# A change to a kernel

A Trainium2 kernel in raw Bass. Each change is traced through the code before it is run; then its result is given, and at the end why.

## The inputs

From the reference program:

~~~python
kernel_name = 'mk_flamingo_gated_d2_seqx_r4_ec4d10'
~~~

The reference program's inputs, by name, type and shape:

~~~text
x: float32 [4, 1024, 256]
ctx_1024: float32 [4, 77, 256]
mask_BxSxS2_bk0: bool [4, 1024, 77]
mask_1x1xSxS2_bk0: bool [1, 1, 1024, 77]
g_xattn: float32 [2]
g_ffn: float32 [2]
L0_xattn_Wq: float32 [256, 256]
L0_xattn_Wk: float32 [256, 256]
L0_xattn_Wv: float32 [256, 256]
L0_ffn_A: float32 [6, 100, 16]
L0_ffn_B: float32 [6, 16, 256]
L0_ffn_w_gate: float32 [256, 6]
L0_ffn_wt_w: float32 [256, 256]
L0_ffn_wt_b: float32 [256]
L0_ffn_wd_w: float32 [256, 256]
L0_ffn_wd_b: float32 [256]
L0_ffn_scale: float32 [1]
L1_xattn_Wv: float32 [16, 16]
L1_xattn_Wk: float32 [16, 16]
L1_xattn_Wq: float32 [16, 16]
L1_xattn_Wo: float32 [256, 256]
L1_xattn_bo: float32 [256]
L1_ffn_g_info: float32 [12, 2, 256]
L1_ffn_W_qkv: float32 [256, 768]
L1_ffn_W_proj: float32 [256, 256]
L1_ffn_b_proj: float32 [256]
~~~

## The kernel

This version passes the check below. Parts that the changes do not touch are left out, as marked.

~~~python
from contextlib import ExitStack
import numpy as np
import concourse.bass as bass
from concourse import mybir
F32 = mybir.dt.float32
BF16 = mybir.dt.bfloat16
U8 = mybir.dt.uint8
ALU = mybir.AluOpType
ACT = mybir.ActivationFunctionType
AX = mybir.AxisListType.X
B, S, C = 4, 1024, 256
KX = 77
H, D = 16, 16
E, L, R = 6, 100, 16
REG = 5
P = 128
T = B * S
NT = T // P
NC = T // 512
TB = S // P
UNITS = B * 4
# ... lines 22 to 27 left out
def build_program(nc, ins, out):
    ctx = ExitStack()
    with ctx:
# ... lines 31 to 34 left out
        X = sb("X", [P, NT, C])
# ... lines 36 to 45 left out
        identF = sb("identF", [P, P])
# ... lines 47 to 50 left out
        def bank(i, n=1):
            return ps[:, 512 * i:512 * (i + n)]
        W = sb("W", [P, 4608])
# ... lines 54 to 81 left out
        blk = sb("blk", [P, 8])
# ... lines 83 to 228 left out
            return HALVES.get(m)
        def score_bank1(n):
            return bank(4 + n % 3)
# ... lines 232 to 238 stand in the diff
        V2 = R3[:, :].rearrange("p (u k n) -> p u k n", u=UNITS, k=TB)
        OT2 = R1[:, :].rearrange("p (j b t) -> p j b t", j=2, b=B)
        PB2 = R5[:, 0:3072].bitcast(BF16).rearrange("p (u a j n) -> p u a j n", u=2, a=3, j=2)
# ... lines 242 to 247 left out
        VST = [R5[:, 1024 * n:1024 * n + 1024].rearrange("p (k j d) -> p k j d", k=TB, j=4) for n in range(2)]
# ... lines 249 to 253 left out
        KM = [R4[:, 2048:3072].bitcast(BF16).rearrange("p (j n) -> p j n", j=4),
              KM1[:, :].rearrange("p (j n) -> p j n", j=4)]
        PR = W[:, 0:4096].rearrange("p (u j n) -> p u j n", u=2, j=4)
# ... lines 257 to 267 stand in the diff
        sm2 = sb("sm2", [P, 936])
        qgc = sm2[:, 0:2]
        qg2 = sm2[:, 2:4]
        qgn = sm2[:, 4:6]
        blk32 = sm2[:, 840:872]
        qgb = sm2[:, 872:936].rearrange("p (j g) -> p j g", j=2)
        sums = W[:, 3840:4352]
        BBm = sm2[:, 24:152]
        Rfull = sm2[:, 152:192].rearrange("p (g r) -> p g r", g=8)
        Rsel = sm2[:, 192:197]
        rmask = sm2[:, 200:208]
# ... lines 279 to 285 stand in the diff
        mm2 = sm2[:, 472:474]
        mmr = sm2[0:2, 474:475]
        mmd = sm2[0:2, 476:478]
        ones2 = sm2[0:2, 480:608]
        mmb = sm2[:, 608:610]
        rng = sm2[:, 610:611]
        rrg = sm2[:, 611:612]
        clsT = sm2[:, 612:676].bitcast(BF16)
        onesb = sm2[0:1, 676:708].bitcast(BF16)
        rmx = sm2[:, 708:712]
        rnm = sm2[:, 712:716]
        rden = sm2[:, 716:720]
# ... lines 298 to 304 left out
        s_c2 = sem("class_constants")
        s_qp = sem("qkv_product")
# ... lines 307 to 313 left out
        s_krs = sem("k_residue")
        s_vf = sem("v_copied")
        s_ql = sem("q_part_l")
        s_kl = sem("k_part_l")
        s_qw = [sem(f"q_parts_written{n}") for n in range(2)]
        s_kw2 = [sem(f"k_parts_written{n}") for n in range(2)]
        s_qrr = sem("register_queries_kept")
# ... lines 321 to 329 left out
        s_crl = sem("register_key_row_loaded")
        s_rq = sem("register_scores")
        s_rm = sem("register_chain")
        s_rex = sem("register_probs")
        s_rpt = sem("register_probs_transposed")
        s_rpc = sem("register_probs_copied")
        s_rv = sem("register_values")
        s_rk = sem("register_masked")
        s_rsm = sem("register_summed")
        s_rgn = sem("register_kept")
# ... lines 340 to 351 left out
        s_od2 = [sem(f"out2_sorted{n}") for n in range(2)]
        s_dd2 = [sem(f"out2_factors_moved{n}") for n in range(2)]
        s_nd2 = sem("out2_divided")
        s_vst = sem("values_staged")
        s_vpre = sem("value_stage_preset")
        s_rc2 = sem("reciprocals")
        s_avg = sem("registers_averaged")
        s_out = sem("output_written")
        CLS_DONE = 23
        STACK2_DMAS = 14
# ... lines 362 to 375 stand in the diff
            add_tiles(2)
            PROLOGUE.append(("register transposes", b))
            add_tiles(2)
            PROLOGUE.append(("register values", b))
# ... lines 380 to 385 stand in the diff
        PLAN = [[("tile", n)] for n in range(32)]
        PLAN[2].insert(0, ("rows", 1))
        PLAN[18].insert(0, ("rows", 0))
        PLAN_LAST = [[] for _ in range(32)]
        PLAN_LAST[2].append(("rows", 1))
        PAIRS0 = 33
        TURNS = sum(len(x) for x in PLAN)
        SMALL = [("rows", 1), ("rows", 0)]
        def small_turn(u, what, arg):
            return 2 * u + SMALL.index((what, arg))
        USERS = [("score", n) for n in range(4 * SHIFT)]
        for u in range(UNITS):
            last = u + 1 == UNITS
# ... lines 399 to 415 left out
        def _(sp):
# ... lines 417 to 426 left out
            for i, n in enumerate(("g_xattn", "g_ffn")):
                sp.dma_start(graw[:, 2 * i:2 * i + 2],
                             ins[n].rearrange("(a n) -> a n", a=1).to_broadcast([P, 2])).then_inc(s_g, 16)
# ... lines 430 to 439 left out
            sp.dma_start(fscale, ins["scale"].rearrange("(a n) -> a n", a=1).to_broadcast([P, 1])).then_inc(s_wf, 16)
            sp.dma_start(wo1[:, :, :], ins["wo1T"].rearrange("(j p) n -> p j n", p=P)).then_inc(s_w1, 16)
            sp.dma_start(wproj[:, :, :], ins["wproj"].rearrange("(j p) n -> p j n", p=P)).then_inc(s_w1, 16)
            sp.dma_start(bo1[:, :], ins["bo1"].rearrange("(a n) -> a n", a=1).to_broadcast([P, C])).then_inc(s_w1, 16)
            sp.dma_start(bp2[:, :], ins["bproj"].rearrange("(a n) -> a n", a=1).to_broadcast([P, C])).then_inc(s_w1, 16)
# ... lines 445 to 483 left out
            def write_qk(dst, c, filled, written):
                rows = slice(C * (c // 2), C * (c // 2) + C)
                t = slice(512 * (c % 2), 512 * (c % 2) + 512)
                sp.wait_ge(filled, c + 1)
                for a in range(3):
                    sp.dma_start(dst[a, rows, t].rearrange("(j p) n -> p j n", p=P),
                                 PB2[:, c % 2, a]).then_inc(written[c % 2], 16)
# ... lines 491 to 498 left out
            def load_class_rows(u, j):
                for dst, k in ((QST[j], 0), (KST[j], 2)):
                    sp.dma_start(dst[NEG_ROW:POS_ROW + 1],
                                 CRu[k:k + 2].rearrange("k u t -> u k t")[u].unsqueeze(1)
                                 .to_broadcast([2, 4, S])).then_inc(s_stk[j], 16)
# ... lines 504 to 517 left out
            def load_max_class_rows(u, j):
                src = CRu.rearrange("k u t -> u k t")[u]
                for t in range(2):
                    v = slice(64 * t + CLS_ROW, 64 * t + MROWS)
                    for g in range(2):
                        sp.dma_start(QMP[j][g][v].rearrange("p (j n) -> p j n", j=2),
                                     src[0:2].unsqueeze(1).to_broadcast([2, 2, S])).then_inc(s_mst[j], 16)
                    sp.dma_start(KM[j][v], src[2:4, 512 * t:512 * t + 512].unsqueeze(1)
                                 .to_broadcast([2, 4, 512])).then_inc(s_mst[j], 16)
# ... lines 527 to 531 left out
            for n in range(2):
                sp.wait_ge(s_qw[n], 48 * (NC // 2))
                sp.wait_ge(s_kw2[n], 48)
            sp.wait_ge(s_sim, NC)
            load_max_parts(0, 0)
            for c in range(3, 6):
                write_qk(KP, c, s_kl, s_kw2)
            sp.wait_ge(s_sc2, CLS_DONE)
            for k in (2, 0, 1, 3):
                for b in range(B):
                    row = TB * (B * k + b)
# ... lines 543 to 552 stand in the diff
            sp.wait_ge(s_qp, 3 * NC)
            for n in range(2):
                sp.wait_ge(s_kw2[n], 48 * (NC // 2))
            load_parts(0, 0)
            load_max_stacks(1, 1)
            def store_row(j, half, filled, n, stored):
# ... lines 559 to 561 left out
                sp.dma_start(QST[j][MAX_ROW:MAX_ROW + 1, :, 512 * half:512 * half + 512],
                             MR[half].rearrange("(h q) n -> h (q n)", h=4).unsqueeze(0)).then_inc(s_row[half], 16)
# ... lines 564 to 568 left out
            load_class_rows(1, 1)
            def sort_out(u, half):
# ... lines 571 to 594 stand in the diff
                sp.dma_start(out[c // 2].rearrange("(i p) c -> p i c", p=P)[:, 4 * (c % 2):4 * (c % 2) + 4, :],
                             X[:, 4 * c:4 * c + 4, :]).then_inc(s_out, 16)
            def body_sp(u, j, last=False, load=True):
# ... lines 598 to 611 stand in the diff
                    load_stacks(u + 2, j)
# ... lines 613 to 619 stand in the diff
        @block.gpsimd
        def _(pool):
            pool.memset(identF[:, :], 0.0).then_inc(s_const, 1)
            pool.memset(blk[:, :], 1.0).then_inc(s_const, 1)
# ... lines 624 to 626 left out
            pool.affine_select(out=identF[:, :], in_=identF[:, :], compare_op=ALU.not_equal, fill=1.0,
                               base=0, pattern=[[-1, P]], channel_multiplier=1).then_inc(s_const, 1)
            pool.wait_ge(s_const, 5)
            pool.tensor_copy(identB[:, :], identF[:, :]).then_inc(s_const, 1)
# ... lines 631 to 635 left out
            def ln_rstd(k, batches=range(B)):
                for b in batches:
                    v = slice(TB * b, TB * b + TB)
                    pool.wait_ge(s_ag, B * k + b + 1)
                    pool.tensor_scalar(rstd[:, v], mv[:, v, 1], LN_EPS, None, ALU.add).then_inc(s_rs, 1)
# ... lines 641 to 673 left out
            def max_rows1(m):
# ... lines 675 to 677 left out
                pool.tensor_copy(Xs[m // 2 % 3][SR:SR1, :, 512 * (m % 2):512 * (m % 2) + 512],
                                 mrow1[:, m % 2].unsqueeze(1).to_broadcast([4, 4, 512])).then_inc(s_mrc, 1)
# ... lines 680 to 684 left out
            for m in range(2 * UNITS):
# ... lines 686 to 689 left out
                if m in (20, 23, 26, 29):
# ... lines 691 to 693 left out
                    pool.tensor_tensor(xs, xs, bo1[:, :].unsqueeze(1).to_broadcast([P, TB, C]), ALU.add).then_inc(s_xb, 1)
                    pool.wait_ge(s_xb, b + 1)
            pool.memset(Rfull, 0.0).then_inc(s_c2, 1)
            pool.memset(regm, 0.0).then_inc(s_c2, 1)
            pool.memset(ones2, 1.0).then_inc(s_c2, 1)
            pool.memset(onesb, 1.0).then_inc(s_c2, 1)
            pool.wait_ge(s_c2, 4)
            for q in range(2):
                v = Rfull[64 * q:64 * q + 64]
                pool.affine_select(out=v, in_=v, compare_op=ALU.not_equal, fill=1.0, base=0,
                                   pattern=[[-REG, 8], [-1, REG]], channel_multiplier=1).then_inc(s_c2, 1)
                pool.wait_ge(s_c2, 5 + q)
            for b in range(B):
                pool.memset(regm[0:REG, TB * b:TB * b + 1], 1.0).then_inc(s_c2, 1)
# ... lines 708 to 717 left out
            for c in range(NC):
                pool.wait_ge(s_km, c + 1)
                pool.tensor_tensor(PB2[:, c % 2, 2], resK, PB2[:, c % 2, 1], ALU.subtract).then_inc(s_kl, 1)
            for n in range(2):
                pool.wait_ge(s_kw2[n], 48 * (NC // 2))
# ... lines 723 to 727 left out
            pool.wait_ge(s_vf, NC)
            def stage_values(u, j):
                pool.tensor_copy(VST[j][:, :, :, 0:D].unsqueeze(1),
                                 V2[:, bass.ds(u, 1)].rearrange("p u k (j d) -> p u k j d", j=4)).then_inc(s_vst, 1)
            for j in range(2):
                stage_values(j, j)
            pool.wait_ge(s_vst, 2)
            pool.wait_ge(s_qp, 3 * NC)
# ... lines 736 to 738 left out
            pool.wait_ge(s_gb, 2)
            pool.wait_ge(s_xn, 4 * NC)
# ... lines 741 to 762 stand in the diff
            act.activation(gates[:, :], graw, ACT.Tanh).then_inc(s_gt, 1)
            for n, (dst, i, rows, cols) in enumerate(
# ... lines 765 to 767 left out
                act.copy(dst, bank(i)[0:rows, 0:cols]).then_inc(s_ksc, 1)
# ... lines 769 to 887 left out
            for c in range(NC):
# ... lines 889 to 891 left out
                act.wait_ge(s_qp, c + 1)
# ... lines 893 to 903 left out
            for c in range(NC):
                act.wait_ge(s_qp, NC + 2 * c + 1)
                if c >= 2:
                    act.wait_ge(s_kw2[c % 2], 48 * (c // 2))
# ... lines 908 to 912 left out
                act.wait_ge(s_krs, c + 1)
                act.copy(PB2[:, c % 2, 1], resK).then_inc(s_km, 1)
# ... lines 915 to 920 stand in the diff
                    act.wait_ge(s_rpt, b)
                act.activation(Pn, bank(4, 2), ACT.Exp, bias=rnm[:, b:b + 1], scale=0.25,
                               accum_out=rden[:, b:b + 1]).then_inc(s_rex, 1)
                act.wait_ge(s_rpt, b + 1)
                if b >= 1:
                    act.wait_ge(s_rv, b)
                act.copy(PnT, bank(6, 2).rearrange("p (k n) -> p k n", k=TB)).then_inc(s_rpc, 1)
            act.wait_ge(s_rv, B)
# ... lines 929 to 935 left out
                    act.activation(PR[:, s % 2, h, :], third_bank("score", 64 * u + n), ACT.Exp,
                                   scale=0.25).then_inc(s_sfree, 1)
# ... lines 938 to 944 stand in the diff
                    def between():
                        if s in (0, 8):
# ... lines 947 to 949 left out
                    elif not last:
# ... lines 951 to 959 left out
        def _(pe):
# ... lines 961 to 1277 left out
            def projection(o, kind, c):
# ... lines 1279 to 1283 left out
                mm.then_inc(s_qp, 1)
            def value_projection(c):
                for i in range(4):
                    for j in range(2):
                        mm = pe.matmul(bank(6 + i // 2)[:, C * (i % 2):C * (i % 2) + C],
# ... lines 1289 to 1294 stand in the diff
            pe.wait_ge(s_qc, 7)
            for c in range(NC):
# ... lines 1297 to 1308 left out
            for c in range(NC):
                if c >= 2:
                    pe.wait_ge(s_krs, c - 1)
                else:
# ... lines 1313 to 1318 stand in the diff
                    pe.wait_ge(s_qr, NC)
                else:
                    pe.wait_ge(s_vf, c)
# ... lines 1322 to 1324 left out
                if c == 3:
                    pe.wait_ge(s_sc2, 9)
                    pe.transpose(bank(0)[0:2, 0:P], mm2, identF[:, :]).then_inc(s_cp, 1)
                if c == 4:
                    pe.wait_ge(s_sc2, 11)
                    pe.matmul(bank(1)[:, 0:2], ones2, mmd, start=True, stop=True).then_inc(s_cp, 1)
                if c == 5:
# ... lines 1332 to 1369 stand in the diff
                return bank(2 * ((p + 1) % 2), 2)
            def take_third(what, n):
# ... lines 1372 to 1384 left out
            def max_rows(o, half):
                pe.transpose(o[0:16, 0:P], MX[:, half].rearrange("p j q -> p (j q)"), identF[:, :]).then_inc(s_turn, 1)
# ... lines 1387 to 1404 left out
            def body_pe(u, j, loads, last=False):
                jn = 1 - j
                p = PAIRS0 + 32 * u
                def turns(entries):
                    for what, arg in entries:
                        if what == "tile":
                            max_tile(p + arg, arg, jn)
                        else:
                            o = take_third("small", small_turn(u, what, arg))
                            pe.wait_ge(s_tfree, p + 16 * (1 - arg))
# ... lines 1415 to 1418 left out
                for n, s in enumerate(ORDER):
# ... lines 1420 to 1431 left out
                    else:
                        if s == 1:
                            pe.wait_ge(s_vst, u + 2)
# ... lines 1435 to 1438 left out
                    if last:
                        project2(n)
                if last:
                    values2(u, 15, j)
            def project2(i):
                c, q = i // 4, i % 4
                n = NC + c
                if i == 0:
                    pe.wait_ge(s_tfree, PAIRS0 + 32 * (UNITS - 1))
# ... lines 1448 to 1453 stand in the diff
                for j in range(2):
                    mm = pe.matmul(o, OT2[:, j, c // 2, 512 * (c % 2) + P * q:512 * (c % 2) + P * q + P],
                                   wproj[:, j, :], start=(q % 2 == 0 and j == 0), stop=(j == 1),
                                   skip_group_check=True)
# ... lines 1458 to 1464 stand in the diff
                    register_scores(arg)
                elif what == "register transposes":
                    register_transposes(arg)
                elif what == "register values":
                    register_values(arg)
                elif what == "register sum":
# ... lines 1471 to 1476 stand in the diff
                    else:
                        o = take_pair(n)
                        pe.wait_ge(s_tfree, n)
                        max_rows(o, arg)
# ... lines 1481 to 1484 left out
            pe.wait_ge(s_rgn, B)
# ... lines 1486 to 1489 left out
            pe.wait_ge(s_vst, 1)
# ... lines 1491 to 1497 left out
        def _(dve):
# ... lines 1499 to 1530 left out
            def maximum0(b):
                sc = bank(4 + 2 * (b % 2), 2)[0:KX, :]
                dve.wait_ge(s_s0, b + 1)
                dve.copy_predicated(sc, M0[:, b, :], masked.to_broadcast([KX, S])).then_inc(s_nb0, 1)
                dve.wait_ge(s_nb0, 3 * b + 1)
                dve.tensor_reduce(mx0[:, b:b + 1], sc, AX, ALU.max).then_inc(s_nb0, 1)
# ... lines 1537 to 1544 left out
            def xattn0_batch(b):
# ... lines 1546 to 1550 left out
                for g in range(4):
                    dve.wait_ge(s_o0, 4 * b + g + 1)
                    xs = X[:, TB * b + 2 * g:TB * b + 2 * g + 2, :]
                    dve.tensor_tensor(xs, bank(g).rearrange("p (i c) -> p i c", i=2), xs, ALU.add).then_inc(s_x1, 1)
# ... lines 1555 to 1557 left out
            def gated_ln(c):
                dve.wait_ge(s_xn, NC + c + 1)
                xs = X[:, 4 * c:4 * c + 4, :]
                dve.scalar_tensor_tensor(xs, ln_chunk_buf(c), gates[:, 2:3], xs, ALU.mult, ALU.add).then_inc(s_xg, 1)
# ... lines 1562 to 1566 left out
            for i in range(3):
                dve.tensor_tensor(bd[:, i, :].rearrange("p (g d) -> p g d", g=8),
                                  w16[:, i, :].unsqueeze(1).to_broadcast([P, 8, 16]),
                                  blk[:, :].unsqueeze(2).to_broadcast([P, 8, 16]), ALU.mult).then_inc(s_bd, 1)
# ... lines 1571 to 1573 left out
            dve.tensor_reduce(gmx, G, AX, ALU.max).then_inc(s_gc, 1)
            dve.wait_ge(s_gc, 1)
            dve.tensor_tensor(eq6, G, gmx.unsqueeze(2).to_broadcast([P, NT, E]), ALU.is_equal).then_inc(s_gc, 1)
            dve.wait_ge(s_gc, 2)
            dve.tensor_tensor(eq6, eq6, wtie.unsqueeze(1).to_broadcast([P, NT, E]), ALU.mult).then_inc(s_gc, 1)
            dve.wait_ge(s_gc, 3)
            dve.tensor_reduce(gm2, eq6, AX, ALU.max).then_inc(s_gc, 1)
            dve.wait_ge(s_gc, 4)
            dve.tensor_tensor(eq6, eq6, gm2.unsqueeze(2).to_broadcast([P, NT, E]), ALU.is_equal).then_inc(s_gc, 1)
            dve.wait_ge(s_gc, 5)
            dve.tensor_copy(OH96[:, :, 0:NB16].rearrange("p i (e r) -> p i e r", e=E),
                            eq6.unsqueeze(3).to_broadcast([P, NT, E, R])).then_inc(s_gc, 1)
# ... lines 1586 to 1599 left out
            def attn_sum(c):
                v = slice(4 * c, 4 * c + 4)
                dve.wait_ge(s_ae, c + 1)
                dve.tensor_reduce(asum[:, v, :], attn[:, v, :], AX, ALU.add).then_inc(s_as, 1)
                dve.wait_ge(s_as, c + 1)
                dve.reciprocal(arec[:, v, :], asum[:, v, :]).then_inc(s_ar, 1)
            for c in range(NC):
# ... lines 1607 to 1609 left out
                dve.tensor_reduce(amx[:, v, :], lg, AX, ALU.max, negate=True).then_inc(s_am, 1)
# ... lines 1611 to 1617 left out
            def replace_zeros(c):
# ... lines 1619 to 1625 left out
                dve.tensor_tensor(v, v, z, ALU.add).then_inc(s_z2, 1)
# ... lines 1627 to 1654 left out
            dve.tensor_scalar(mb1, M1u, -1.0, BIG, ALU.add, ALU.mult).then_inc(s_mk1, 1)
            dve.tensor_copy(I4.rearrange("p (j n) -> p j n", j=4),
                            identB[0:KX, 0:KX].unsqueeze(1).to_broadcast([KX, 4, KX])).then_inc(s_mk1, 1)
# ... lines 1658 to 1678 left out
            def normalise1(m):
# ... lines 1680 to 1688 left out
                dve.tensor_tensor(dst.rearrange("p q (j d) -> p q j d", j=4), O[:, :, :, 0:D],
                                  rc1.unsqueeze(3).to_broadcast([P, 4, 4, D]), ALU.mult).then_inc(s_on, 1)
# ... lines 1691 to 1702 left out
            dve.tensor_copy(blk32[:, 0:8], blk[:, :]).then_inc(s_bd, 1)
# ... lines 1704 to 1706 left out
            dve.tensor_copy(BBm.rearrange("p (g d) -> p g d", g=8),
                            blk[:, :].unsqueeze(2).to_broadcast([P, 8, 16])).then_inc(s_qc, 1)
# ... lines 1709 to 1712 left out
            def x3_batch(b):
                for c in (2 * b, 2 * b + 1):
# ... lines 1715 to 1717 left out
                    dve.scalar_tensor_tensor(xs, bank(4 + 2 * (c % 2), 2).rearrange("p (i n) -> p i n", i=4),
                                             gates[:, 1:2], xs, ALU.mult, ALU.add).then_inc(s_x3, 1)
# ... lines 1720 to 1747 left out
            for c in range(NC):
# ... lines 1749 to 1752 left out
                if c % 2 == 0:
                    dve.tensor_copy(QR[:, :, c // 2, :], q[:, :, 0:REG]).then_inc(s_qrr, 1)
# ... lines 1755 to 1772 left out
            def class_chain(c):
                if c == 0:
                    keep_sums(NC - 2)
                    keep_sums(NC - 1)
                    dve.wait_ge(s_c2, 6 + B)
# ... lines 1778 to 1793 left out
                if c == 4:
                    dve.wait_ge(s_cp, 2)
                    link(dve.tensor_copy(mmb, bank(1)[:, 0:2]))
                    link(dve.tensor_tensor(rng, mmb[:, 0:1], mmb[:, 1:2], ALU.add))
                    link(dve.reciprocal(rrg, rng))
                    link(dve.tensor_scalar(simc, simc, mmb[:, 1:2], rrg, ALU.add, ALU.mult))
                    link(dve.tensor_scalar(tmp32, simc, 0.9, None, ALU.is_gt))
                    link(dve.tensor_scalar(simr, regm, -1.0, 1.0, ALU.mult, ALU.add))
                    link(dve.tensor_tensor(tmp32, tmp32, simr, ALU.mult))
                    link(dve.tensor_tensor(cls[:, 1, :], tmp32, regm, ALU.add))
                    link(dve.tensor_scalar(cls[:, 0, :], cls[:, 1, :], -1.0, 1.0, ALU.mult, ALU.add))
                    link(dve.tensor_scalar(cls[:, 2, :], tmp32, -BIG, None, ALU.mult))
                    link(dve.tensor_scalar(cls[:, 3, :], cls[:, 0, :], -BIG, None, ALU.mult))
# ... lines 1807 to 1812 stand in the diff
                dve.tensor_copy(KT[:, :, 512 * c:512 * c + 512], k)
                if c >= 1:
                    dve.wait_ge(s_kl, c)
# ... lines 1816 to 1821 stand in the diff
                b, t = c // 2, 4 * (c % 2)
                for g in range(4):
                    vv = dve.tensor_copy(V2[:, 4 * b + g, t:t + 4, :],
# ... lines 1825 to 1847 stand in the diff
                dve.wait_ge(s_rc2, b + 1)
                dve.wait_ge(s_rv, b + 1)
                if b >= 1:
                    dve.wait_ge(s_rsm, b)
                for j in range(2):
                    v = slice(64 * j, 64 * j + 64)
                    dve.scalar_tensor_tensor(omk[v, j].rearrange("p (g d) -> p g d", g=8),
                                             bank(6)[v, 0:P].rearrange("p (g d) -> p g d", g=8), rrd[v, b:b + 1],
                                             rmask[v].unsqueeze(2).to_broadcast([64, 8, D]), ALU.mult,
                                             ALU.mult).then_inc(s_rk, 1)
            def register_kept(b):
                dve.wait_ge(s_rsm, b + 1)
                dve.tensor_scalar(regT[:, :, b, :], bank(7)[:, 0:2 * REG].rearrange("p (j r) -> p j r", j=2), 0.5,
                                  None, ALU.mult).then_inc(s_rgn, 1)
            def turn_wait(n):
                dve.wait_ge(s_turn, n + 1)
            def reduce_tile(n, p, a):
                half, q, h = a // 16, a // 4 % 4, a % 4
                turn_wait(n)
                dve.tensor_reduce(MX[:, half, h, q:q + 1], bank(2 * ((p + 1) % 2), 2), AX, ALU.max).then_inc(s_tfree, 1)
# ... lines 1868 to 1875 stand in the diff
                if what == "register scores":
                    register_maximum(arg)
                elif what == "register values":
                    register_masked(arg)
                elif what == "register sum":
                    register_kept(arg)
                elif what == "tile":
                    reduce_tile(n, n, arg)
                    n += 1
                elif what == "rows":
                    dve.wait_ge(s_rq, B)
                    rows_turn(n, bank(2 * ((n + 1) % 2)), arg, s_tfree)
                    n += 1
            for i in range(LEAD):
                reduce_tile(n + i, n + i, 32 - LEAD + i)
            def body_dve(u, last=False):
# ... lines 1892 to 1901 stand in the diff
                    n += 1
            def average_registers(batches):
                for j in range(2):
                    o = OT2[:, j, batches, 0:REG]
                    dve.scalar_tensor_tensor(o, o, 0.5, regT[:, j, batches, :], ALU.mult, ALU.add).then_inc(s_avg, 1)
            def x4_chunk(c):
                dve.wait_ge(s_wo, NC + c + 1)
                dve.wait_ge(s_xb, B + c // 2 + 1)
                xs = X[:, 4 * c:4 * c + 4, :]
                dve.scalar_tensor_tensor(xs, bank(2 * (c % 2), 2).rearrange("p (i n) -> p i n", i=4),
# ... lines 1912 to 1930 stand in the diff
    import concourse.bacc as _bacc
    from concourse import mybir as _mybir
# ... lines 1933 to 1973 left out
~~~

## The check

Each version is built for the chip and then run in the instruction-level simulator with its race detector on. The run must end, and the outputs must be finite and agree with the reference within bounds. A version can fail by a data race, a semaphore race, a deadlock, NaN or inf, wrong values, a read of memory that it has not written, or a refusal by the build. The simulator fills memory that was never written with NaN and refuses most reads of bytes that still belong to an earlier tile. The race detector takes semaphore waits and drains, with what follows from them, as order. Queue order serves between TensorE's matmuls and transposes, except in the row-tile case below; on another engine it does not order a compute instruction's write after an earlier compute instruction's read, whatever the distance. It also counts as data races, when nothing orders them, two engines on one PSUM bank and 32-partition quadrant, reads included; two matmuls from different row tiles of one tiling mode into one bank and quadrant; and two Pool instructions in which different Q7 cores both read or both write the same 16 partitions, the cores being counted from each operand's start partition. A wait on an engine's compute instruction covers its earlier compute instructions. Most reads of SBUF or PSUM bytes last written under another tensor's name are refused, padding included.

## Change 1, to the kernel above

~~~diff
--- before.py
+++ after.py
@@ -232,7 +232,8 @@
         QP = nc.dram_tensor("q_parts", (3, B * C, S), BF16).ap()
         KP = nc.dram_tensor("k_parts", (3, B * C, S), BF16).ap()
         MR = nc.dram_tensor("max_rows", (2, 16, P), BF16).ap()
-        DR = nc.dram_tensor("sum_factors", (2, 4 * 512), F32).ap()
+        DN = nc.dram_tensor("sum_rows", (2, 2, 8, 512), F32).ap()
+        DR = nc.dram_tensor("sum_factors", (2, 2, 8, 512), F32).ap()
         CR = nc.dram_tensor("class_rows", (4, B, 4, S), BF16).ap()
         XNT3 = R2[:, :].rearrange("p (j t) -> p j t", j=2)
         KT = R1[:, :].rearrange("p (j t) -> p j t", j=2)
@@ -257,11 +258,12 @@
         XNf = XN[:, :, :, :].rearrange("p u i c -> p (u i c)")
         Oe2 = XNf[:, 0:1024].rearrange("p (u n) -> p u n", u=2)
         Den2 = [W[:, 4096:4608], XNf[:, 1152:1664]]
+        Rd2 = XNf[:, 1664:1728].rearrange("p (u n) -> p u n", u=2)
         mro = XNf[0:16, 1024:1152].bitcast(BF16).rearrange("p (u n) -> p u n", u=2)
         crow = XNf[0:1, 0:2048].bitcast(BF16)
         Pn = W[:, 0:1024]
         PnT = W[:, 1024:2048].rearrange("p (k n) -> p k n", k=TB)
-        Qbd = W[:, 2048:2560].rearrange("p (b j n) -> p b j n", b=B, j=2)
+        Qbd = W[:, 2816:3328].rearrange("p (b j n) -> p b j n", b=B, j=2)
         omk = W[:, 2560:2816].rearrange("p (j n) -> p j n", j=2)
         rn2 = W[:, 2816:3328]
         dt2 = W[:, 3328:3840]
@@ -279,7 +281,6 @@
         regm = sm2[:, 208:240]
         QR = sm2[:, 240:280].rearrange("p (j b r) -> p j b r", j=2, b=B)
         regT = QR
-        Rd2 = sm2[:, 760:792].rearrange("p (u n) -> p u n", u=2)
         simc = sm2[:, 280:312]
         cls = sm2[:, 312:440].rearrange("p (k i) -> p k i", k=4)
         tmp32 = sm2[:, 440:472]
@@ -362,14 +363,13 @@
         QM_ORDER, KM_ORDER, CLS_ROW, MROWS = (0, 0, 1), (0, 1, 0), 48, 50
         MSTACK_DMAS = (12 + 3 * 2 + 4 + 2)
         LEAD = 6
-        PROLOGUE, left = [("register scores", 0)], list(range(32 - LEAD))
+        PROLOGUE, left = [], list(range(32 - LEAD))
         def add_tiles(n):
             for a in left[:n]:
                 PROLOGUE.append(("tile", a))
                 if a == 15:
                     PROLOGUE.append(("rows", 0))
             del left[:n]
-        add_tiles(2)
         for b in range(B):
             if b + 1 < B:
                 PROLOGUE.append(("register scores", b + 1))
@@ -380,6 +380,7 @@
             add_tiles(1)
             PROLOGUE.append(("register sum", b))
             add_tiles(1)
+        add_tiles(2)
         assert not left
         SHIFT = 2
         ORDER = [(n + SHIFT) % 16 for n in range(16)]
@@ -543,10 +544,10 @@
                     sp.dma_start(CR[k, b].rearrange("g (i n) -> i g n", n=P),
                                  clsT[row:row + TB].unsqueeze(1).to_broadcast([TB, 4, P])
                                  ).then_inc(s_clw if k != 2 else s_clw2, 16)
-            write_qk(KP, 6, s_kl, s_kw2)
             sp.wait_ge(s_clw2, 16 * B)
             sp.dma_start(crow.rearrange("p (b t) -> p b t", b=B),
                          CR[2, :, 0, :].unsqueeze(0)).then_inc(s_crl, 16)
+            write_qk(KP, 6, s_kl, s_kw2)
             sp.wait_ge(s_clw, 16 * 3 * B)
             load_max_class_rows(0, 0)
             write_qk(KP, 7, s_kl, s_kw2)
@@ -571,24 +572,24 @@
                 b, rows, j = u // 4, 64 * (u % 2), u // 2 % 2
                 sp.wait_ge(s_oe2, 2 * u + half + 2)
                 for h in range(4):
-                    sp.dma_start(Rd2[32 * h:32 * h + 32, half, :],
-                                 Oe2[32 * h + 16:32 * h + 17, half, :].rearrange("p (a n) -> p a n", a=32)
-                                 ).then_inc(s_od2[half], 16)
-                for h in range(4):
                     v = slice(rows + 16 * h, rows + 16 * h + 16)
                     sp.dma_start(OT2[v, j, b, 512 * half:512 * half + 512],
                                  Oe2[32 * h:32 * h + 16, half, :]).then_inc(s_od2[half], 16)
-            def spread_factors(u, half):
-                rows = 64 * (u % 2)
-                sp.wait_ge(s_rc2, B + 2 * u + half + 1)
-                if u >= 1:
-                    sp.wait_ge(s_dd2[half], 32 * u)
-                sp.dma_start(DR[half].rearrange("(p n) -> p n", p=P), Rd2[:, half, :]).then_inc(s_dd2[half], 16)
-                sp.wait_ge(s_dd2[half], 32 * u + 16)
-                if u >= 2:
-                    sp.wait_ge(s_nd2, 2 * (u - 2) + half + 1)
-                sp.dma_start(Den2[half][rows:rows + 64, :],
-                             DR[half].rearrange("(h n) -> h n", h=4).unsqueeze(1).to_broadcast([4, 16, 512])
+                sp.dma_start(DN[u // 2 % 2, half, 4 * (u % 2):4 * (u % 2) + 4],
+                             Oe2[16:P:32, half, :]).then_inc(s_od2[half], 16)
+            def load_sums(k, half):
+                sp.wait_ge(s_od2[half], 80 * (2 * k + 2))
+                if k >= 1:
+                    sp.wait_ge(s_nd2, 2 * (k - 1) + half + 1)
+                sp.dma_start(Rd2[:, half, :],
+                             DN[k % 2, half].rearrange("g (a n) -> (g a) n", a=16)).then_inc(s_dd2[half], 16)
+            def store_factors(k, half):
+                sp.wait_ge(s_rc2, B + 2 * k + half + 1)
+                sp.dma_start(DR[k % 2, half].rearrange("g (a n) -> (g a) n", a=16),
+                             Rd2[:, half, :]).then_inc(s_dd2[half], 16)
+            def spread_factors(k, half):
+                sp.wait_ge(s_dd2[half], 48 * k + 32)
+                sp.dma_start(Den2[half], DR[k % 2, half].unsqueeze(1).to_broadcast([8, 16, 512])
                              ).then_inc(s_dd2[half], 16)
             def store_out(c):
                 sp.wait_ge(s_x3, NC + c + 1)
@@ -598,14 +599,24 @@
                 store_row(j, 1, s_bfree, small_turn(u, "rows", 1) + 1, u)
                 if load:
                     load_max_stacks(u + 2, j)
-                if u >= 1:
-                    spread_factors(u - 1, 1)
+                if u >= 3 and u % 2 == 1:
+                    for half in range(2):
+                        store_factors((u - 3) // 2, half)
                 sort_out(u, 0)
+                if u >= 2:
+                    for half in range(2):
+                        if u % 2 == 0:
+                            load_sums((u - 2) // 2, half)
+                        else:
+                            spread_factors((u - 3) // 2, half)
                 if not last:
                     store_row(1 - j, 0, s_bfree, small_turn(u, "rows", 0) + 1, u + 1)
-                spread_factors(u, 0)
-                if last:
-                    for c in range(3):
+                else:
+                    load_sums(UNITS // 2 - 1, 0)
+                    store_out(0)
+                    store_factors(UNITS // 2 - 1, 0)
+                    spread_factors(UNITS // 2 - 1, 0)
+                    for c in range(1, 3):
                         store_out(c)
                 if load:
                     sp.wait_ge(s_sco, 64 * (u + 1))
@@ -613,7 +624,9 @@
                 sort_out(u, 1)
             for u in range(UNITS):
                 body_sp(u, u % 2, last=u + 1 == UNITS, load=u + 2 < UNITS)
-            spread_factors(UNITS - 1, 1)
+            load_sums(UNITS // 2 - 1, 1)
+            store_factors(UNITS // 2 - 1, 1)
+            spread_factors(UNITS // 2 - 1, 1)
             for c in range(3, NC):
                 store_out(c)
             sp.wait_ge(s_out, 16 * NC)
@@ -741,22 +754,20 @@
             for b in range(B):
                 xs = X[:, TB * b:TB * b + TB, :]
                 pool.tensor_tensor(xs, xs, bp2[:, :].unsqueeze(1).to_broadcast([P, TB, C]), ALU.add).then_inc(s_xb, 1)
-            def divide_out(u, half):
-                b, rows, j = u // 4, 64 * (u % 2), u // 2 % 2
-                v, n = slice(rows, rows + 64), 2 * u + half
-                pool.wait_ge(s_od2[half], 128 * (u + 1))
-                pool.wait_ge(s_dd2[half], 32 * (u + 1))
-                den = Den2[half][v, :]
-                o = OT2[v, j, b, 512 * half:512 * half + 512]
-                pool.tensor_tensor(o, o, den, ALU.mult).then_inc(s_nd2, 1)
-                pool.wait_ge(s_nd2, n + 1)
+            def divide_out(k, half):
+                pool.wait_ge(s_od2[half], 80 * (2 * k + 2))
+                pool.wait_ge(s_dd2[half], 48 * (k + 1))
+                o = OT2[:, k % 2, k // 2, 512 * half:512 * half + 512]
+                pool.tensor_tensor(o, o, Den2[half], ALU.mult).then_inc(s_nd2, 1)
             for u in range(UNITS):
-                divide_out(u, 0)
+                if u >= 3 and u % 2 == 1:
+                    for half in range(2):
+                        divide_out((u - 3) // 2, half)
                 if u + 2 < UNITS:
                     pool.wait_ge(s_pv2, 2 + 16 * (u + 1))
                     stage_values(u + 2, u % 2)
-                    pool.wait_ge(s_vst, u + 3)
-                divide_out(u, 1)
+            for half in range(2):
+                divide_out(UNITS // 2 - 1, half)
         @block.scalar
         def _(act):
             act.wait_ge(s_g, 32)
@@ -915,6 +926,7 @@
                 if c == 1:
                     act.wait_ge(s_smk, 2 * NC)
                     act.activation(rn2, rn2, ACT.Sqrt).then_inc(s_rp, 1)
+                    act.preload_act_table_set("natural_log_exp_and_others")
             for b in range(B):
                 act.wait_ge(s_rm, 2 * b + 2)
                 if b >= 1:
@@ -938,7 +950,7 @@
             def copy_out2(u, half):
                 act.wait_ge(s_pv2, 16 * u + 8 * half + 10)
                 if u >= 1:
-                    act.wait_ge(s_od2[half], 128 * u)
+                    act.wait_ge(s_od2[half], 80 * u)
                 act.copy(Oe2[:, half, :], bank(7)).then_inc(s_oe2, 1)
             def body_act(u, last=False):
                 for s in ORDER:
@@ -1289,6 +1301,39 @@
                                        XNT3[:, j, 512 * c + P * i:512 * c + P * i + P], wqkv[:, j, 2 * C:3 * C],
                                        start=(i % 2 == 0 and j == 0), stop=(j == 1), skip_group_check=True)
                 mm.then_inc(s_qp, 1)
+            def register_scores(b):
+                if b >= 1:
+                    pe.wait_ge(s_rex, b)
+                for q in range(2):
+                    t = slice(S * b + 512 * q, S * b + 512 * q + 512)
+                    for j in range(2):
+                        o = bank(4 + q)[64 * j:64 * j + 64, :]
+                        pe.matmul(o, Qbd[:, b, j, :], KT[:, j, t], start=True, stop=False)
+                        mm = pe.matmul(o, onesb, crow[:, t], start=False, stop=True)
+                mm.then_inc(s_rq, 1)
+            def register_transposes(b):
+                pe.wait_ge(s_rex, b + 1)
+                if b >= 1:
+                    pe.wait_ge(s_rgn, b)
+                else:
+                    pe.wait_ge(s_vf, NC)
+                for k in range(TB):
+                    mm = pe.transpose(bank(6 + k // 4)[:, P * (k % 4):P * (k % 4) + P], Pn[:, P * k:P * k + P],
+                                      identF[:, :])
+                mm.then_inc(s_rpt, 1)
+            def register_values(b):
+                pe.wait_ge(s_rpc, b + 1)
+                for j in range(2):
+                    for k in range(TB):
+                        mm = pe.matmul(bank(6)[64 * j:64 * j + 64, 0:P], PnT[:, k, 64 * j:64 * j + 64],
+                                       V2[:, 4 * b + 2 * j:4 * b + 2 * j + 2, k, :],
+                                       start=(k == 0), stop=(k == TB - 1))
+                mm.then_inc(s_rv, 1)
+            def register_sum(b):
+                pe.wait_ge(s_rk, 2 * b + 2)
+                for j in range(2):
+                    mm = pe.matmul(bank(7)[:, REG * j:REG * j + REG], omk[:, j, :], Rsel, start=True, stop=True)
+                mm.then_inc(s_rsm, 1)
             transposes3(0)
             pe.wait_ge(s_onc, NC)
             pe.wait_ge(s_wq3, 16)
@@ -1313,6 +1358,11 @@
                     pe.wait_ge(s_xt, NC * 3)
                     pe.wait_ge(s_qr, NC - 1)
                 projection(k_pair(c), 1, c)
+                if c == NC - 1:
+                    pe.wait_ge(s_krs, NC - 1)
+                    pe.wait_ge(s_qrr, B + 3)
+                    pe.wait_ge(s_crl, 16)
+                    register_scores(0)
                 if c == 0:
                     sim_transposes(NC - 2)
                     sim_products(NC - 1)
@@ -1332,38 +1382,6 @@
                     pe.wait_ge(s_sc2, CLS_DONE - 1)
                     pe.transpose(bank(0)[:, 0:P], cls.rearrange("p k i -> p (k i)"), identF[:, :]).then_inc(s_cp, 1)
             pe.wait_ge(s_sc2, CLS_DONE)
-            pe.wait_ge(s_crl, 16)
-            def register_scores(b):
-                if b >= 1:
-                    pe.wait_ge(s_rex, b)
-                for q in range(2):
-                    t = slice(S * b + 512 * q, S * b + 512 * q + 512)
-                    for j in range(2):
-                        o = bank(4 + q)[64 * j:64 * j + 64, :]
-                        pe.matmul(o, Qbd[:, b, j, :], KT[:, j, t], start=True, stop=False)
-                        mm = pe.matmul(o, onesb, crow[:, t], start=False, stop=True)
-                mm.then_inc(s_rq, 1)
-            def register_transposes(b):
-                pe.wait_ge(s_rex, b + 1)
-                if b >= 1:
-                    pe.wait_ge(s_rgn, b)
-                for k in range(TB):
-                    mm = pe.transpose(bank(6 + k // 4)[:, P * (k % 4):P * (k % 4) + P], Pn[:, P * k:P * k + P],
-                                      identF[:, :])
-                mm.then_inc(s_rpt, 1)
-            def register_values(b):
-                pe.wait_ge(s_rpc, b + 1)
-                for j in range(2):
-                    for k in range(TB):
-                        mm = pe.matmul(bank(6)[64 * j:64 * j + 64, 0:P], PnT[:, k, 64 * j:64 * j + 64],
-                                       V2[:, 4 * b + 2 * j:4 * b + 2 * j + 2, k, :],
-                                       start=(k == 0), stop=(k == TB - 1))
-                mm.then_inc(s_rv, 1)
-            def register_sum(b):
-                pe.wait_ge(s_rk, 2 * b + 2)
-                for j in range(2):
-                    mm = pe.matmul(bank(7)[:, REG * j:REG * j + REG], omk[:, j, :], Rsel, start=True, stop=True)
-                mm.then_inc(s_rsm, 1)
             def take_pair(p):
                 if p >= 2:
                     pe.wait_ge(s_tfree, p - 1)
@@ -1448,6 +1466,8 @@
                     pe.wait_ge(s_avg, 2)
                 if i == 4 * (NC - 2):
                     pe.wait_ge(s_avg, 4)
+                if i == 4 * (NC - 1):
+                    pe.wait_ge(s_nd2, UNITS)
                 if q == 0 and c >= 2:
                     pe.wait_ge(s_x3, n - 1)
                 o = bank(2 * (c % 2) + q // 2)[:, C * (q % 2):C * (q % 2) + C]
@@ -1458,7 +1478,6 @@
                 if q == 3:
                     mm.then_inc(s_wo, 1)
             pe.sem_inc(s_pv2, 2)
-            pe.wait_ge(s_qrr, B + 3)
             n = 0
             for what, arg in PROLOGUE:
                 if what == "register scores":
@@ -1471,6 +1490,7 @@
                     register_sum(arg)
                 else:
                     if n == 0:
+                        pe.wait_ge(s_krs, NC)
                         pe.wait_ge(s_mst[0], 16 * MSTACK_DMAS)
                     if what == "tile":
                         max_tile(n, arg, 0)
@@ -1807,6 +1827,22 @@
                 if c == 5:
                     dve.wait_ge(s_cp, 3)
                     link(dve.tensor_copy(clsT, bank(0)[:, 0:P]))
+            def register_operands():
+                dve.memset(W[:, 2560:3328], 0.0).then_inc(s_qrr, 1)
+                dve.wait_ge(s_qrr, B + 1)
+                for j in range(2):
+                    dve.tensor_tensor(Qbd[:, :, j, 0:8 * REG].rearrange("p b (g r) -> p b g r", g=8),
+                                      QR[:, j].unsqueeze(2).to_broadcast([P, B, 8, REG]),
+                                      blk[:, :].unsqueeze(1).unsqueeze(3).to_broadcast([P, B, 8, REG]),
+                                      ALU.mult).then_inc(s_qrr, 1)
+                dve.tensor_reduce(rmask, Rfull, AX, ALU.add).then_inc(s_c2, 1)
+                dve.tensor_reduce(Rsel, Rfull.rearrange("p g r -> p r g"), AX, ALU.add).then_inc(s_c2, 1)
+                dve.wait_ge(s_c2, 8 + B)
+            def register_maximum(b):
+                dve.wait_ge(s_rq, b + 1)
+                dve.tensor_reduce(rmx[:, b:b + 1], bank(4, 2), AX, ALU.max).then_inc(s_rm, 1)
+                dve.wait_ge(s_rm, 2 * b + 1)
+                dve.tensor_scalar(rnm[:, b:b + 1], rmx[:, b:b + 1], -0.25, None, ALU.mult).then_inc(s_rm, 1)
             for c in range(NC):
                 k = k_pair(c).rearrange("p (j t) -> p j t", j=2)
                 dve.wait_ge(s_kh, c + 1)
@@ -1816,6 +1852,8 @@
                 else:
                     dve.wait_ge(s_sim, NC)
                 dve.tensor_tensor(resK, k, PB2[:, c % 2, 0], ALU.subtract).then_inc(s_krs, 1)
+                if c == NC - 1:
+                    register_maximum(0)
                 dve.wait_ge(s_qp, NC + 2 * c + 2)
                 if c == 0:
                     dve.wait_ge(s_ql, NC)
@@ -1825,23 +1863,9 @@
                                          bank(6, 2).rearrange("p (i n) -> p i n", i=4)[:, :, 64 * g:64 * g + 64])
                 vv.then_inc(s_vf, 1)
                 class_chain(c)
+                if c == 5:
+                    register_operands()
             assert ch[0] == CLS_DONE
-            dve.wait_ge(s_qp, 3 * NC)
-            dve.memset(W[:, 2048:2816], 0.0).then_inc(s_qrr, 1)
-            dve.wait_ge(s_qrr, B + 1)
-            for j in range(2):
-                dve.tensor_tensor(Qbd[:, :, j, 0:8 * REG].rearrange("p b (g r) -> p b g r", g=8),
-                                  QR[:, j].unsqueeze(2).to_broadcast([P, B, 8, REG]),
-                                  blk[:, :].unsqueeze(1).unsqueeze(3).to_broadcast([P, B, 8, REG]),
-                                  ALU.mult).then_inc(s_qrr, 1)
-            dve.tensor_reduce(rmask, Rfull, AX, ALU.add).then_inc(s_c2, 1)
-            dve.tensor_reduce(Rsel, Rfull.rearrange("p g r -> p r g"), AX, ALU.add).then_inc(s_c2, 1)
-            dve.wait_ge(s_c2, 8 + B)
-            def register_maximum(b):
-                dve.wait_ge(s_rq, b + 1)
-                dve.tensor_reduce(rmx[:, b:b + 1], bank(4, 2), AX, ALU.max).then_inc(s_rm, 1)
-                dve.wait_ge(s_rm, 2 * b + 1)
-                dve.tensor_scalar(rnm[:, b:b + 1], rmx[:, b:b + 1], -0.25, None, ALU.mult).then_inc(s_rm, 1)
             def register_masked(b):
                 dve.wait_ge(s_rex, b + 1)
                 dve.reciprocal(rrd[:, b:b + 1], rden[:, b:b + 1]).then_inc(s_rc2, 1)
@@ -1868,8 +1892,8 @@
             def rows_turn(n, o, half, free):
                 turn_wait(n)
                 dve.tensor_scalar(mro[:, half, :], o[0:16, 0:P], -1.0, None, ALU.mult).then_inc(free, 1)
-            def invert_sums(u, half):
-                dve.wait_ge(s_od2[half], 128 * (u + 1))
+            def invert_sums(k, half):
+                dve.wait_ge(s_dd2[half], 48 * k + 16)
                 dve.reciprocal(Rd2[:, half, :], Rd2[:, half, :]).then_inc(s_rc2, 1)
             n = 0
             for what, arg in PROLOGUE:
@@ -1892,10 +1916,9 @@
                 n = PAIRS0 + TURNS * u
                 for what, arg in sum(PLAN_LAST if last else PLAN, []):
                     if what == "tile":
-                        if arg == 6 and u >= 1:
-                            invert_sums(u - 1, 1)
-                        if arg == 20:
-                            invert_sums(u, 0)
+                        if arg == 24 and u >= 2 and u % 2 == 0:
+                            for half in range(2):
+                                invert_sums((u - 2) // 2, half)
                         reduce_tile(n, PAIRS0 + 32 * u + arg, arg)
                     else:
                         rows_turn(n, third_bank("small", small_turn(u, what, arg)), arg, s_bfree)
@@ -1912,19 +1935,19 @@
                                          gates[:, 3:4], xs, ALU.mult, ALU.add).then_inc(s_x3, 1)
             for u in range(UNITS):
                 if u + 1 == UNITS:
-                    dve.wait_ge(s_nd2, 8 * (B - 1))
+                    dve.wait_ge(s_nd2, 4 * (B - 1))
                     average_registers(slice(0, B - 1))
                 body_dve(u, last=u + 1 == UNITS)
             x4_chunk(0)
-            invert_sums(UNITS - 2, 1)
-            invert_sums(UNITS - 1, 0)
+            invert_sums(UNITS // 2 - 1, 0)
             for c in range(1, 3):
                 x4_chunk(c)
-            invert_sums(UNITS - 1, 1)
-            x4_chunk(3)
-            dve.wait_ge(s_nd2, 2 * UNITS)
+            dve.wait_ge(s_nd2, UNITS - 1)
             average_registers(slice(B - 1, B))
-            for c in range(4, NC):
+            for c in range(3, 5):
+                x4_chunk(c)
+            invert_sums(UNITS // 2 - 1, 1)
+            for c in range(5, NC):
                 x4_chunk(c)
 def kernel(**inputs):
     import numpy as _np
~~~

### Trace

1. Hunks in order.
- DRAM: `DN` (2,2,8,512) is new and `DR` takes the same shape.
- Views: `Rd2` moves to XNf 1664:1728. `Qbd` moves to W 2816:3328, which are `rn2`'s bytes.
- PROLOGUE: ("register scores", 0) leaves, and two tiles move to the end.
- SP: crow is loaded before `write_qk(KP, 6)`. `sort_out` makes 5 DMAs. `load_sums`, `store_factors` and `spread_factors` run per unit pair k.
- Pool: one divide per pair and half, over 128 partitions.
- ACT: a table preload is added, and the `s_od2` factor becomes 80.
- PE: register functions move earlier, and scores(0) runs inside c == 7.
- DVE: `register_operands` runs at c == 5, `register_maximum(0)` at c == 7, and `invert_sums` works per pair.
- Tail: waits on `s_nd2` become 12, UNITS - 1 and UNITS.

2. Shapes. `DN[k % 2, half]` is (8,512). With a=16 it becomes (128,32), and `Rd2[:, half, :]` is 128 by 32. Spreading (8,16,512) onto `Den2[half]` puts sum row g on partitions 16g to 16g+15. `sort_out` writes g = 4*(u%2)+h and OT2 rows 64*(u%2)+16h, so g*16 matches. `Oe2[16:P:32, half, :]` names partitions 16, 48, 80, 112 through dim 0, which is where the Trainium skill's DMA page says a DMA takes its partitions. `crow` already reaches XNf 2048, so `Rd2` fits.

3. `s_od2` counts. Each unit and half gives 4 + 1 DMAs, so 80. At u=2 SP issues `sort_out(2,0)`, then waits `s_od2[0] >= 80*2`. Could unit 2's own increments fill that count? The DMA page warns of this for DMAs sharing a semaphore. `copy_out2(2,0)` waits `80 * u` = 160 on ACT before `s_oe2`, and `sort_out(2,0)` waits `s_oe2`, so all 160 had landed before the new DMAs were issued. Half 1 at u=2 has exactly 160 issued. The last pair has 80*16 in all. The counts are unambiguous.

4. `s_dd2` per half and k: load 48k+16, store 48k+32, spread 48k+48. Store waits `s_rc2`, whose invert waited 48k+16; spread waits 48k+32. The next load waits `s_nd2 >= 2(k-1)+half+1`, whose divide waited 48k. Only one DMA is ever in flight on each semaphore.

5. Reuse.
- `DN[k%2]` is rewritten by units 2k and 2k+1. The old read, `load_sums(k-2)`, was issued at body 2k-2, and SP waited on 48(k-2)+32 at body 2k-1.
- `DR[k%2]` is rewritten after `s_nd2` covered divide(k-1), hence the older spread.
- `Den2[half]` is rewritten by spread(k) after load(k) waited for divide(k-1, half).
- `Rd2`'s store read is over before the next load by the same chain.
- Row 0 of `Rd2` overlaps `crow`; the first load follows values of unit 1, which PE issues after all register scores.

Each rewrite stands behind a printed wait.

6. Pair pipeline, cycle check. At u=2, tile 24, DVE waits load(0). SP needs `s_bfree` from PLAN[2], then `s_oe2` for half 0, which ACT gives after PE's eighth value, well before tile 24. At u=3 SP stores, sorts and spreads, and Pool divides pair 0 and then stages values 5. PE needs those at body 4, s==1. At u=14 DVE inverts pair 6, and at u=15 SP stores and spreads it. DVE before body 15 waits `s_nd2 >= 12`, that is pairs 0 to 5, divided by Pool at u=13. No cycle.

7. Tail. SP in body 15 does load(7,0), which needs `s_nd2` 13, from divide(6,0), spread just before. Then `store_out(0)` needs x4(0), which precedes DVE's invert(7,0). DVE does x4(1) and x4(2), then waits 15 = 14 + divide(7,0); SP's store and spread of (7,0) precede its waits for chunks 1 and 2. x4(3) and x4(4) need projections of batches 1 and 2 only. Then invert(7,1) waits load(7,1), which SP reaches after `store_out(2)` and `sort_out(15,1)`. Divide(7,1) makes 16, and PE's chunk 7 (i=28) waits UNITS = 16. Chunk 6 waits `s_avg` 4, after 15, which covers columns 0:512 of both j. The register columns lie in half 0, so `s_nd2` 15 suffices for `average_registers`.

8. Pool without the removed `s_nd2` and `s_vst` waits. Divides of two halves touch disjoint columns, all starting at partition 0, so each Q7 core keeps its own 16 partitions. `stage_values` overwrites VST only after `s_pv2`, and PE's reads followed `s_vst`. Nothing on Pool now needs those waits.

9. Register operands at c == 5. `dve.memset(W[:, 2560:3328], 0.0)` zeroes omk and the new Qbd. Is `rn2` dead? The chain at c == 4 consumes `simc`, and cls and clsT follow with linked instructions, so the printed use of norms is over. Lines 1778 to 1793, holding the reads, are left out. Semaphore counts: `s_qrr` is 4 copies, memset 5, two products 7 = B+3. `s_c2` 6+B was waited at class_chain(0), then two more give 8+B.

10. scores(0) at c == 7. It writes banks 4 and 5 after `s_krs` NC-1 = 7, that is chunk 6's pair read. Tile 0 uses banks 2 and 3 and now waits `s_krs` NC, which fits chunk 7 there; `k_pair` itself is left out. KT columns 0:1024 came from c = 0 and 1, covered by `s_krs`; Qbd by `s_qrr`; crow by `s_crl`. crow needs clsT from c == 5 and no later K write. ACT at c=6 and c=7 needs `s_kw2` 144, from chunks up to 4 and 5, already written. `register_maximum(0)` waits only PE's scores, and PE's next `s_vf` 7 comes from c=6. No deadlock.

11. Does the early exp write to Pn (W 0:1024) meet a live operand? The placement of `wqkv` and `resK` is in left-out lines, so no overlap can be shown. PnT is written only after transposes(0), which now wait `s_vf` NC; that also frees banks 6 and 7. The old `dve.wait_ge(s_qp, 3 * NC)` equals what c=7 already waits, NC+16 = 24.

12. PROLOGUE. Tiles are 6 per b times 4, plus 2 = 26, so `assert not left` holds. Row turn 0 follows tile 15, now in b=2 after scores(3) was issued, and its DVE wait `s_rq >= B` (4) is reachable: PE's scores(3) needs `s_rex` 3, from maximum(2), which DVE did in b=1. PE and DVE follow the same list; both did b=0 scores beforehand.

13. ACT preload follows the Sqrt; later printed ACT functions are Exp and copy. The ScalarE page gives that set exp and says copy is in every set.

14. No fault stands in the printed lines. The riskiest new access is scores(0) into banks 4 and 5 during the K/V loop, closed by `pe.wait_ge(s_krs, NC - 1)`. The residual risk is W aliasing or bank assignment in unseen lines, which could show as a data race or as wrong values. The forecast is a pass.

Verdict before the run: it passes the check (chance of passing: 77 in 100).

### Result

The version passed the check. It also gave the right result on a Trainium2 chip.

## Why change 1 passed

A near version failed with a semaphore race:

~~~text
SemaphoreRace: SP (I-710) increments semaphore 248:out2_factors_moved0 from 48 to 64 and is not ordered after Pool (I-1824)'s wait for it >= 48, which can be met by SP (I-647) (incremented it to 48) and also by this update: on hardware the wait may pass after either.
~~~

From that version to this one:

~~~diff
--- before.py
+++ after.py
@@ -580,4 +580,6 @@
             def load_sums(k, half):
                 sp.wait_ge(s_od2[half], 80 * (2 * k + 2))
+                if k >= 1:
+                    sp.wait_ge(s_nd2, 2 * (k - 1) + half + 1)
                 sp.dma_start(Rd2[:, half, :],
                              DN[k % 2, half].rearrange("g (a n) -> (g a) n", a=16)).then_inc(s_dd2[half], 16)
@@ -588,6 +590,4 @@
             def spread_factors(k, half):
                 sp.wait_ge(s_dd2[half], 48 * k + 32)
-                if k >= 1:
-                    sp.wait_ge(s_nd2, 2 * (k - 1) + half + 1)
                 sp.dma_start(Den2[half], DR[k % 2, half].unsqueeze(1).to_broadcast([8, 16, 512])
                              ).then_inc(s_dd2[half], 16)
~~~

The easiest place to break is `s_dd2[half]`, one semaphore that counts load, store and spread of every pair. Pool's `pool.wait_ge(s_dd2[half], 48 * (k + 1))` must be met by the spread of pair k alone.

In this version `load_sums` first runs `sp.wait_ge(s_nd2, 2 * (k - 1) + half + 1)`. For k=1, half 0 that is 1, the increment of `divide_out(0, 0)`, whose own wait for 48 has passed by then. Only then can the count go from 48 to 64.

The near version had that line in `spread_factors`, after the load. The next pair's load could be issued while the spread was still in flight and Pool still waiting. Its message names exactly this: SP (I-710) takes `out2_factors_moved0` from 48 to 64, unordered after Pool (I-1824)'s wait for >= 48, which SP (I-647) is meant to meet. Likely I-710 is `load_sums(1, 0)` and I-647 `spread_factors(0, 0)`; the message gives no names.

The rule comes from the message. The Trainium skill's DMA page adds the chip side: with two DMAs in flight on one semaphore, the later one's early increments can fill the count, so Pool could multiply by unlanded `Den2`. That version on a chip: not run.

The trace in hindsight. Step 4 decided it: it found that each load waits for the previous pair's divide, "whose divide waited 48k", so one DMA at a time is in flight on `s_dd2`. The near run confirms that this wait matters.



Step 14 ranked another access as riskiest, scores(0) in banks 4 and 5. The pass settles that doubt for the simulator, and the chip result was right. Steps 9, 10 and 11 rested on left-out lines: the norm reads, `k_pair`, and the places of `wqkv` and `resK`. Step 11 compared the removed wait for 24 with c=7, but the moved memset runs at c=5, after a wait for only 20; the pass settles that gap in the simulator.

To carry over. When several successive DMAs count on one semaphore and another engine waits for an intermediate value, check that the next round's first DMA is issued only after something that follows that wait or the increments that it counts, not merely that a later DMA of the round is held back.
